# Two cross-attention layers with a routed expert layer and a quantised feed-forward

A Trainium2 kernel in raw Bass, and a series of changes to it. Each change is traced through the code, then its result is given.

The kernel keeps all 64 token tiles in `X` and passes them through cross-attention, a routed expert layer, a second cross-attention and a quantised feed-forward layer. The main blocks give their engines lists of (lag, stage) pairs, and `pipelined` runs each list: in step s a stage with lag L works on tile s - L, and the stages of one step run in list order, with a prologue, a loop and an epilogue in which stages drop out as they pass the last tile. In layer 0 of `attention` the lags `LX, LP, LS, LE, LN, LT, LV, LO` are 1 to 8. The tensor engine writes projections, scores and transposes to PSUM, the vector and scalar engines take them out, and GpSimd subtracts the row maximum and normalises. Within a block, counting semaphores alone order the engines, and most buffers have two slots (`u`) or four (`w`).

## The inputs

The reference program's inputs, by name, type and shape:

~~~text
x: float32 [128, 64, 128]
ctx_1024: float32 [128, 64, 128]
mask_SxS2_ik0: int32 [64, 64]
g_xattn: float32 [2]
g_ffn: float32 [2]
L0_xattn_wq: float32 [128, 128]
L0_xattn_bq: float32 [128]
L0_xattn_wk: float32 [128, 128]
L0_xattn_bk: float32 [128]
L0_xattn_wv: float32 [128, 128]
L0_xattn_bv: float32 [128]
L0_xattn_wo: float32 [128, 128]
L0_xattn_bo: float32 [128]
L0_xattn_time_decay: float32 []
L0_ffn_router_ln_scale: float32 [128]
L0_ffn_router_ln_bias: float32 [128]
L0_ffn_router_w: float32 [8, 128]
L0_ffn_router_b: float32 [8]
L0_ffn_expert_ln_scale: float32 [8, 128]
L0_ffn_expert_ln_bias: float32 [8, 128]
L0_ffn_w1: float32 [8, 512, 128]
L0_ffn_b1: float32 [8, 512]
L0_ffn_w2: float32 [8, 128, 512]
L0_ffn_b2: float32 [8, 128]
L1_xattn_w_q: float32 [128, 1024]
L1_xattn_w_k: float32 [128, 1024]
L1_xattn_w_v: float32 [128, 1024]
L1_xattn_out_w: float32 [128, 1024]
L1_xattn_out_b: float32 [128]
L1_ffn_w1: float32 [512, 128]
L1_ffn_conv_w: float32 [512, 1, 3]
L1_ffn_conv_b: float32 [512]
L1_ffn_w2: float32 [128, 512]
~~~

## The kernel

This version passes the check below. Parts that the changes do not touch are left out, as marked.

~~~python
from contextlib import ExitStack
import numpy as np
import concourse.bass as bass
import concourse.mybir as mybir
F32 = mybir.dt.float32
BF16 = mybir.dt.bfloat16
I32 = mybir.dt.int32
U32 = mybir.dt.uint32
ALU = mybir.AluOpType
ACT = mybir.ActivationFunctionType
AX = mybir.AxisListType
P = 128
B, S, D = 128, 64, 128
T = B * S
NT = T // P
H = 16
HP = H // 2
DK0 = D // H
DK1 = 64
E, F = 8, 512
FM = F // P
G4 = 4
NG = NT // G4
NGR = 2 * NG + E - 1
SLOTS = NGR * G4 * P
EXW = 2 * F + D + FM + 2
ROUND = 1.5 * 2.0 ** 23
def wait(eng, sem, value):
    if isinstance(value, int) and value <= 0:
        return
    eng.wait_ge(sem, value)
def pipelined(eng, n, stages, turns=4):
    depth = max(lag for lag, _ in stages)
    first = 4 + depth
    first += -first % turns
    def step(s, turn, lo, hi):
        for lag, fn in stages:
            if lo <= lag <= hi:
                fn(s - lag, (turn - lag) % 2, (turn - lag) % 4, (turn - lag) % 8)
    for s in range(first):
        step(s, s, 0, s)
    with eng.Fori(first // turns, n // turns) as i:
        for turn in range(turns):
            step(turns * i + turn, turn, 0, depth)
    for s in range(n // turns * turns, n + depth):
        step(s, s, max(0, s - n + 1), depth)
def build(nc, a, out):
    keep = ExitStack()
    with keep:
        def kept(name, shape, dt=F32):
            return keep.enter_context(nc.sbuf_tensor(name, shape, dt))
        X = kept("X", [P, NT, D])
# ... lines 53 to 58 left out
        norm_done = keep.enter_context(nc.semaphore("norm_done"))
        norm_rooted = keep.enter_context(nc.semaphore("norm_rooted"))
        norm_inverted = keep.enter_context(nc.semaphore("norm_inverted"))
        passed = keep.enter_context(nc.semaphore("passed"))
# ... lines 63 to 68 left out
                def _(act):
                    act.wait_ge(norm_inverted, phase + 1)
                    nc.scalar.activation(rstd[:], r[:], ACT.Sqrt).then_inc(norm_rooted, 1)
                @block.vector
                def _(dve):
                    def link(ins):
                        links[0] += 1
                        ins.then_inc(norm_done, 1)
                        dve.wait_ge(norm_done, links[0])
# ... lines 78 to 93 left out
        with ExitStack() as ctx:
            x_in = [ctx.enter_context(nc.semaphore(f"x_in{c}")) for c in range(4)]
            const_in = ctx.enter_context(nc.semaphore("const_in"))
            stats_done = ctx.enter_context(nc.semaphore("stats_done0"))
            gates_done = ctx.enter_context(nc.semaphore("gates_done"))
            block = ctx.enter_context(nc.Block())
            CH = 4
            per = NT // CH
            @block.sync
            def _(sp):
                xt = a["x"].rearrange("(t p) d -> p t d", p=P)
                for c in range(CH):
                    sp.dma_start(X[:, c * per:(c + 1) * per, :], xt[:, c * per:(c + 1) * per, :]).then_inc(x_in[c], 16)
            @block.scalar
            def _(act):
                act.dma_start(ident[:], a["ident"]).then_inc(const_in, 16)
                act.dma_start(gate[:], a["gates"]).then_inc(const_in, 16)
                act.wait_ge(const_in, 32)
                nc.scalar.activation(gate[:], gate[:], ACT.Tanh).then_inc(gates_done, 1)
            @block.vector
            def _(dve):
                for c in range(CH):
                    dve.wait_ge(x_in[c], 16)
                    for t in range(c * per, (c + 1) * per):
                        nc.vector.bn_stats(stats[:, t, :], X[:, t, :]).then_inc(stats_done, 1)
                dve.wait_ge(stats_done, NT)
# ... lines 120 to 124 left out
        with ExitStack() as ctx:
            def held(name, shape, dt=F32):
                return ctx.enter_context(nc.sbuf_tensor(name, shape, dt))
            xs = nc.dram_tensor("rows_in", (SLOTS, D), F32, kind="Internal").ap()
            ys = nc.dram_tensor("rows_out", (SLOTS, D), F32, kind="Internal").ap()
# ... lines 130 to 140 left out
        with ExitStack() as ctx:
            stored = ctx.enter_context(nc.semaphore("stored"))
            block = ctx.enter_context(nc.Block())
            @block.sync
            def _(sp):
                sp.dma_start(out.rearrange("(t p) d -> p t d", p=P), X[:]).then_inc(stored, 16)
                sp.wait_ge(stored, 16)
def attention(nc, a, layer, X, ident, gate, stats, mean, rstd, att=None, weight=None, slot=None, ys=None, passed=None):
    L = f"L{layer}"
    scale = (1.0 / np.sqrt(DK0)) if layer == 0 else 1.0 / np.sqrt(DK1)
    scale = float(np.float32(scale))
    with ExitStack() as ctx:
        def sb(name, shape, dt=F32):
            return ctx.enter_context(nc.sbuf_tensor(f"{L}{name}", shape, dt))
        def sem(name):
            return ctx.enter_context(nc.semaphore(f"{L}{name}"))
        def ps(name, shape):
            return ctx.enter_context(nc.psum_tensor(f"{L}{name}", shape, F32))
# ... lines 159 to 165 left out
        PT = sb("PT", [P, 2, HP, P])
# ... lines 167 to 170 left out
        if layer == 0:
# ... lines 172 to 176 left out
            QT = sb("QT", [P, 2, 4, P])
            KT = sb("KT", [P, 2, 4, P])
            V = sb("V", [P, 2, 2, HP, 32])
            OT = sb("OT", [P, 2, 2, P])
            decay = sb("decay", [P, 1])
        else:
            A, C = att["A"], att["C"]
            HT = sb("HT", [P, 2, H, P])
            V = sb("V", [P, 2, 2, HP, P])
# ... lines 186 to 189 left out
        if layer == 0:
            with ExitStack() as setup:
                w_in = setup.enter_context(nc.semaphore(f"{L}w_in"))
                zeroed = setup.enter_context(nc.semaphore(f"{L}zeroed"))
                made = setup.enter_context(nc.semaphore(f"{L}made"))
                block = setup.enter_context(nc.Block())
                @block.gpsimd
                def _(pool):
                    nc.gpsimd.memset(wo[:], 0.0).then_inc(zeroed, 1)
                    nc.gpsimd.memset(QT[:], 0.0).then_inc(zeroed, 1)
                    nc.gpsimd.memset(V[:], 0.0).then_inc(zeroed, 1)
# ... lines 201 to 222 left out
        names = ([] if layer == 0 else ["sr_ready", "x_one", "x_mid", "x_mid_stats", "st_chain", "inverted", "rooted",
                                        "rstd_ready"]) + ["xn_ready", "xnT_ps", "xnT_ready", "qk_ps", "vp_ps", "h_ps", "h_ready", "q_ready", "k_ready",
                 "v_ready", "scores_ps", "scores_out", "top_ready", "shifted", "exp_ready", "den_ready", "rden_ready",
                 "probs_ready", "PT_ps", "PT_ready", "pv_ps", "OT_ready", "out_ps", "out_taken", "x_new", "x_stats"]
# ... lines 227 to 229 left out
        cv_in = [sem(f"cv_in{u}") for u in range(2)]
        LX, LP, LS, LE, LN, LT, LV, LO = (lag + (0 if layer == 0 else 8) for lag in (1, 2, 3, 4, 5, 6, 7, 8))
        LF, LA, LQ, LM = 0, 3, 4, 5
        LL = LX - 1
        block = ctx.enter_context(nc.Block())
        k_sem, k_per = (s["qk_ps"], 1) if layer == 0 else (s["h_ps"], 4)
        v_per = 1 if layer == 0 else 4
        @block.sync
        def _(sp):
            def load_k(t, u, w, z8):
                wait(sp, k_sem, k_per * (t - 1))
                sp.dma_start(ctxT[:, u, :], a["ctxT"][:, bass.ds(t * P, P)]).then_inc(ctx_in[u], 16)
            def load_v(t, u, w, z8):
                wait(sp, s["vp_ps"], v_per * (t - 1))
                sp.dma_start(ctxV[:, u, :], a["ctxT"][:, bass.ds(t * P, P)]).then_inc(cv_in[u], 16)
            pipelined(sp, NT, [(0, load_k), (LN - LL, load_v)])
        @block.tensor
        def _(pe):
            mm = nc.tensor.matmul
            def turn_x(t, u, w, z8):
                wait(pe, s["xn_ready"], t + 1)
                if layer == 0:
                    wait(pe, s["q_ready"], t - 1)
                wait(pe, s["xnT_ready"], t)
                nc.tensor.transpose(psX[:, 0:P], xn[:, u, :], ident[:]).then_inc(s["xnT_ps"], 1)
            def project_qk(t, u, w, z8):
                wait(pe, ctx_in[u], 8 * (t - u) + 16)
                wait(pe, s["k_ready"], t)
                wait(pe, s["v_ready"], t + LP - LT)
                mm(psY[:, 0, 0:P], wk[:], ctxT[:, u, :], start=True, stop=True)
                newest = t + 1 + LP - LX
                if isinstance(newest, int) and newest > NT:
                    newest = NT
                wait(pe, s["xnT_ready"], newest)
                mm(psX[:, P:2 * P], wq[:], xnT[:, w, :], start=True, stop=True).then_inc(s["qk_ps"], 1)
            def project_v(t, u, w, z8):
                wait(pe, cv_in[u], 8 * (t - u) + 16)
                wait(pe, s["v_ready"], t)
                newest = t + 1 + LT - LP
                if isinstance(newest, int) and newest > NT:
                    newest = NT
                wait(pe, s["k_ready"], newest)
                for b in range(2):
                    for p in range(2):
                        rhs = wv[:].rearrange("i (j p d) -> i p j d", p=2, d=DK0)[:, p, :, :]
                        last = mm(psY[64 * p:64 * p + 64, 0, 256 + 64 * b:320 + 64 * b], ctxV[:, u, 64 * b:64 * b + 64],
                                  rhs, start=True, stop=True)
                last.then_inc(s["vp_ps"], 1)
            def project_h(t, u, w, z8):
                wait(pe, ctx_in[u], 8 * (t - u) + 16)
                for c in range(4):
                    wait(pe, s["h_ready"], 4 * t + c - 1)
                    if c < 2:
                        wait(pe, s["v_ready"], 4 * (t + LP - 1 - LT) + c + 3)
                    for i in range(4):
                        last = mm(psY[:, c % 2, i * P:(i + 1) * P], A[:, 4 * c + i, :], ctxT[:, u, :], start=True, stop=True)
                    last.then_inc(s["h_ps"], 1)
            def project_c(t, u, w, z8):
                wait(pe, cv_in[u], 8 * (t - u) + 16)
                for c in range(4):
                    b, half = c // 2, c % 2
                    wait(pe, s["v_ready"], 4 * t + c - 1)
                    if c < 2:
                        newest = t + LT - LP
                        if isinstance(newest, int) and newest >= NT:
                            newest = NT - 1
# ... lines 296 to 299 left out
                    last.then_inc(s["vp_ps"], 1)
            def scores(t, u, w, z8):
                wait(pe, s["scores_out"], t)
                if layer == 0:
                    wait(pe, s["q_ready"], t + 1)
                    wait(pe, s["k_ready"], t + 1)
                    for g in range(4):
# ... lines 307 to 316 left out
                last.then_inc(s["scores_ps"], 1)
            def turn_probs(t, u, w, z8):
                wait(pe, s["probs_ready"], t + 1)
                wait(pe, s["PT_ready"], t)
                for j in range(HP):
                    last = nc.tensor.transpose(psT[:, j, :], sc[:, w, 2 * j:2 * j + 2, :].rearrange("q h k -> q (h k)"),
                                               ident[:])
                last.then_inc(s["PT_ps"], 1)
            def times_v(t, u, w, z8):
                wait(pe, s["PT_ready"], t + 1)
                wait(pe, s["v_ready"], v_per * (t + 1))
                if layer == 0:
                    wait(pe, s["OT_ready"], t)
                    for j in range(HP):
                        r = 32 * (j % 4)
                        for b in range(2):
                            c = (j // 4) * P + 64 * b
                            last = mm(psO[r:r + 32, c:c + 64], V[:, u, b, j, :], PT[:, u, j, 64 * b:64 * b + 64],
                                      start=True, stop=True)
                else:
                    wait(pe, s["out_taken"], t)
                    for j in range(HP):
                        for b in range(2):
                            last = mm(psO[64 * b:64 * b + 64, 0:D], PT[:, u, j, 64 * b:64 * b + 64],
                                      V[:, u, b, j, :], start=(j == 0), stop=(j == HP - 1))
                last.then_inc(s["pv_ps"], 1)
            def project_out(t, u, w, z8):
                wait(pe, s["OT_ready"], t + 1)
                wait(pe, s["out_taken"], t)
                for jh in range(2):
                    last = mm(psY[:, 1, 0:D], OT[:, u, jh, :], wo[:, jh, :], start=(jh == 0), stop=(jh == 1))
                last.then_inc(s["out_ps"], 1)
            if layer == 0:
                pipelined(pe, NT, [(LX, turn_x), (LS, scores), (LP, project_qk), (LT, turn_probs), (LV, times_v),
                                   (LO, project_out), (LT, project_v)])
            else:
                pipelined(pe, NT, [(LX, turn_x), (LP, project_h), (LS, scores), (LT, project_c), (LT, turn_probs),
                                   (LV, times_v)])
        @block.vector
        def _(dve):
            vec = nc.vector
            def layernorm(t, u, w, z8):
                wait(dve, s["xnT_ps"], t - 1)
                vec.tensor_scalar(xn[:, u, :], X[:, bass.ds(t, 1), :], mean[:, bass.ds(t, 1)], rstd[:, bass.ds(t, 1)],
                                  ALU.subtract, ALU.mult).then_inc(s["xn_ready"], 1)
            def address(t, u, w, z8):
                wait(dve, rows_in[w], 8 * (t - w))
                vec.tensor_copy(sr[:, w:w + 1, :], slot[:, bass.ds(t, 1), :]).then_inc(s["sr_ready"], 1)
            def collect(t, u, w, z8):
                c = bass.ds(t, 1)
                wait(dve, rows_in[w], 8 * (t - w) + 32)
                vec.scalar_tensor_tensor(x1[:, u:u + 1, :], yr[:, w, 0:1, :], weight[:, c, 0], X[:, c, :], ALU.mult,
                                         ALU.add).then_inc(s["x_one"], 1)
                dve.wait_ge(s["x_one"], t + 1)
                vec.scalar_tensor_tensor(X[:, c, :], yr[:, w, 1:2, :], weight[:, c, 1], x1[:, u:u + 1, :], ALU.mult,
                                         ALU.add).then_inc(s["x_mid"], 1)
                dve.wait_ge(s["x_mid"], t + 1)
                vec.bn_stats(stats[:, c, :], X[:, c, :]).then_inc(s["x_mid_stats"], 1)
            CA = 7
            def variances(t, u, w, z8):
                if w != 3:
                    return
                c = bass.ds(t - 3, 4)
                k = [0]
                def link(ins):
                    k[0] += 4
                    ins.then_inc(s["st_chain"], 4)
                    dve.wait_ge(s["st_chain"], CA * (t - 3) + k[0])
# ... lines 385 to 394 left out
            def refine(t, u, w, z8):
# ... lines 396 to 399 left out
                def link(ins):
                    k[0] += 4
                    ins.then_inc(s["rstd_ready"], 4)
                    dve.wait_ge(s["rstd_ready"], 4 * (t - 3) + k[0])
                wait(dve, s["rooted"], t + 1)
                link(vec.tensor_tensor(q[:], root[:], root[:], ALU.mult))
                link(vec.scalar_tensor_tensor(q[:], q[:], -0.5, v[:], ALU.mult, ALU.mult))
                link(vec.tensor_scalar(q[:], q[:], 1.5, None, ALU.add))
                link(vec.tensor_tensor(rstd[:, c], root[:], q[:], ALU.mult))
            def take_k(t, u, w, z8):
                wait(dve, s["qk_ps"], t + 1)
                wait(dve, s["scores_ps"], t - 1)
                k_in = psY[:, 0, 0:P].unsqueeze(1).broadcast_to([P, 4, P])
                pick = one_of_4[:].unsqueeze(2).broadcast_to([P, 4, P])
                vec.scalar_tensor_tensor(KT[:, u, :, :], k_in, bk[:, 0:1], pick, ALU.add, ALU.mult).then_inc(s["k_ready"], 1)
            def take_v(t, u, w, z8):
                wait(dve, s["vp_ps"], t + 1)
                wait(dve, s["pv_ps"], t - 1)
                for p in range(2):
                    r = slice(64 * p, 64 * p + 64)
                    src = psY[r, 0, 256:384].rearrange("k (b j d) -> k b j d", b=2, d=DK0)
                    add = bv[r, :].rearrange("k (j p d) -> k p j d", p=2, d=DK0)[:, p, :, :]
                    for b in range(2):
                        last = vec.tensor_tensor(V[r, u, b, :, DK0 * p:DK0 * p + DK0], src[:, b, :, :], add, ALU.add)
                last.then_inc(s["v_ready"], 1)
            def add_bias(t, u, w, z8):
                wait(dve, s["scores_ps"], t + 1)
                wait(dve, s["PT_ps"], t - 3)
                vec.tensor_tensor(sc[:, w, :, :], psS[:], bias[:].unsqueeze(1).broadcast_to([P, H, S]),
                                  ALU.add).then_inc(s["scores_out"], 1)
                dve.wait_ge(s["scores_out"], t + 1)
                vec.tensor_reduce(top[:, u, :], sc[:, w, :, :], AX.X, ALU.max).then_inc(s["top_ready"], 1)
            def sums(t, u, w, z8):
                wait(dve, s["exp_ready"], t + 1)
                vec.tensor_reduce(den[:, u, :], sc[:, w, :, :], AX.X, ALU.add).then_inc(s["den_ready"], 1)
                dve.wait_ge(s["den_ready"], t + 1)
                wait(dve, s["probs_ready"], t - 1)
                vec.reciprocal(rden[:, u, :], den[:, u, :]).then_inc(s["rden_ready"], 1)
            def residual(t, u, w, z8):
                wait(dve, s["out_ps"] if layer == 0 else s["pv_ps"], t + 1)
                src = psY[:, 1, 0:D] if layer == 0 else psO[:, 0:D]
                vec.tensor_tensor(o1[:, u, :], src, bo[:], ALU.add).then_inc(s["out_taken"], 1)
                dve.wait_ge(s["out_taken"], t + 1)
                vec.tensor_tensor(X[:, bass.ds(t, 1), :], X[:, bass.ds(t, 1), :], o1[:, u:u + 1, :],
                                  ALU.add).then_inc(s["x_new"], 1)
                dve.wait_ge(s["x_new"], t + 1)
                vec.bn_stats(stats[:, bass.ds(t, 1), :], X[:, bass.ds(t, 1), :]).then_inc(s["x_stats"], 1)
            if layer == 0:
                stages = [(0, layernorm), (LV, take_v), (LO + 1, residual), (LN, sums), (LS, add_bias), (LP, take_k)]
            else:
                stages = [(LM, refine), (LL, layernorm), (LF, address), (LA, collect), (LA, variances),
                          (LV + 1, residual), (LN, sums), (LS, add_bias)]
            pipelined(dve, NT, stages)
            dve.wait_ge(s["x_stats"], NT)
        @block.gpsimd
        def _(pool):
            def wide(v):
                return v.unsqueeze(2).broadcast_to([P, H, S])
            def shift(t, u, w, z8):
                wait(pool, s["top_ready"], t + 1)
                nc.gpsimd.tensor_tensor(sc[:, w, :, :], sc[:, w, :, :], wide(top[:, u, :]),
                                        ALU.subtract).then_inc(s["shifted"], 1)
            def normalise(t, u, w, z8):
                wait(pool, s["rden_ready"], t + 1)
                nc.gpsimd.tensor_tensor(sc[:, w, :, :], sc[:, w, :, :], wide(rden[:, u, :]),
                                        ALU.mult).then_inc(s["probs_ready"], 1)
            def fetch(t, u, w, z8):
                wait(pool, s["sr_ready"], t + 1)
                wait(pool, s["x_mid"], t - 3)
                pool.sem_inc(passed, 1)
                for k in range(2):
                    nc.gpsimd.indirect_dma_start(yr[:, w, k, :], None, ys,
                                                 bass.IndirectOffsetOnAxis(ap=sr[:, w, k:k + 1].bitcast(U32), axis=0)
                                                 ).then_inc(rows_in[w], 16)
            pipelined(pool, NT, [(LN, normalise), (LS, shift)] + ([] if layer == 0 else [(LF, fetch)]))
        @block.scalar
        def _(act):
            def take_xT(t, u, w, z8):
                wait(act, s["xnT_ps"], t + 1)
                wait(act, s["qk_ps"] if layer == 0 else s["scores_ps"], t - 3)
                nc.scalar.activation(xnT[:, w, :], psX[:, 0:P], ACT.Copy).then_inc(s["xnT_ready"], 1)
            def take_q(t, u, w, z8):
                wait(act, s["qk_ps"], t + 1)
                wait(act, s["scores_ps"], t - 1)
                for g in range(4):
                    r = slice(32 * g, 32 * g + 32)
                    last = nc.scalar.activation(QT[r, u, g, :], psX[r, P:2 * P], ACT.Identity, bias=bq[r, 0:1])
                last.then_inc(s["q_ready"], 1)
            def take_h(t, u, w, z8):
                wait(act, s["scores_ps"], t - 1)
                for c in range(4):
                    wait(act, s["h_ps"], 4 * t + c + 1)
                    nc.scalar.activation(HT[:, u, 4 * c:4 * c + 4, :], psY[:, c % 2, :].rearrange("f (h k) -> f h k", h=4),
                                         ACT.Copy).then_inc(s["h_ready"], 1)
            def take_c(t, u, w, z8):
                wait(act, s["pv_ps"], t - 1)
                for c in range(4):
                    wait(act, s["vp_ps"], 4 * t + c + 1)
                    nc.scalar.activation(V[:, u, c // 2, 4 * (c % 2):4 * (c % 2) + 4, :],
                                         psY[:, c % 2, :].rearrange("f (h k) -> f h k", h=4), ACT.Copy).then_inc(s["v_ready"], 1)
            def exps(t, u, w, z8):
                wait(act, s["shifted"], t + 1)
                nc.scalar.activation(sc[:, w, :, :], sc[:, w, :, :], ACT.Exp, scale=scale).then_inc(s["exp_ready"], 1)
            def take_probs(t, u, w, z8):
                wait(act, s["PT_ps"], t + 1)
                wait(act, s["pv_ps"], t - 1)
                nc.scalar.activation(PT[:, u, :, :], psT[:], ACT.Copy).then_inc(s["PT_ready"], 1)
            def take_o(t, u, w, z8):
                wait(act, s["pv_ps"], t + 1)
                wait(act, s["out_ps"], t - 1)
                nc.scalar.activation(OT[:, u, :, :], psO[:, 0:2 * P].rearrange("r (j q) -> r j q", j=2),
                                     ACT.Copy).then_inc(s["OT_ready"], 1)
            if layer == 0:
                pipelined(act, NT, [(LE, exps), (LX, take_xT), (LP, take_q), (LT, take_probs), (LV, take_o)])
            else:
                def roots(t, u, w, z8):
                    if w != 3:
                        return
                    wait(act, s["inverted"], t + 1)
                    wait(act, s["rstd_ready"], 4 * (t - 3))
                    nc.scalar.activation(root[:], r[:], ACT.Sqrt).then_inc(s["rooted"], 4)
                pipelined(act, NT, [(LP, take_h), (LX, take_xT), (LE, exps), (LT, take_c), (LT, take_probs), (LQ, roots)])
def router(nc, a, X, ident, gate, mean, rstd, weight, slot, owner, xs):
    with ExitStack() as ctx:
        def sb(name, shape, dt=F32):
            return ctx.enter_context(nc.sbuf_tensor(f"R{name}", shape, dt))
        def sem(name):
            return ctx.enter_context(nc.semaphore(f"R{name}"))
        rln = sb("rln", [P, 2])
        rw = sb("rw", [P, 2, E])
        rb = sb("rb", [P, P])
        rbias = sb("rbias", [P, E])
        rank = sb("rank", [P, E])
        group_no = sb("group_no", [P, NGR])
        before = sb("before", [P, P])
        ones = sb("ones", [P, P])
        zero = sb("zero", [P, G4 * D])
        logits = sb("logits", [P, NT, E])
        first = sb("first", [P, NT, E])
        other = sb("other", [P, NT, E])
        both = sb("both", [P, NT, E])
        upto = [sb(f"upto{i}", [P, NT, E]) for i in range(2)]
# ... lines 542 to 550 left out
        psr = ctx.enter_context(nc.psum_tensor("Rpsr", [P, 512], F32))
        psx = ctx.enter_context(nc.psum_tensor("Rpsx", [P, 2, G4, P], F32))
        psl = ctx.enter_context(nc.psum_tensor("Rpsl", [P, 2, 512], F32))
        psn = ctx.enter_context(nc.psum_tensor("Rpsn", [P, 2, NT * E], F32))
# ... lines 555 to 568 left out
        def _(pool):
            nc.gpsimd.memset(zero[:], 0.0).then_inc(s["zero_ready"], 1)
            nc.gpsimd.memset(ones[:], 1.0).then_inc(s["zero_ready"], 1)
        @block.tensor
        def _(pe):
# ... lines 574 to 577 left out
            def turn(t, u, w, z8):
                wait(pe, s["xn_ready"], t + 1)
                wait(pe, s["xT_ready"], t - 1)
                for i in range(G4):
                    last = nc.tensor.transpose(psx[:, u, i, :], xn[:, u, i, :], ident[:])
                last.then_inc(s["xT_ps"], 1)
            def logit(t, u, w, z8):
                wait(pe, s["xT_ready"], t + 1)
                wait(pe, s["l_ready"], t - 1)
                for i in range(G4):
                    last = mm(psl[:, u, i * E:(i + 1) * E], xT[:, u, i, :], rw[:, 1, :], start=True, stop=True)
                last.then_inc(s["l_ps"], 1)
            pipelined(pe, NG, [(1, turn), (2, logit)])
            pe.wait_ge(s["zero_ready"], 2)
            pe.wait_ge(s["both_ready"], 1)
# ... lines 593 to 595 left out
        def _(act):
            def take(t, u, w, z8):
                wait(act, s["xT_ps"], t + 1)
                wait(act, s["l_ps"], t - 1)
                nc.scalar.activation(xT[:, u, :, :], psx[:, u, :, :], ACT.Copy).then_inc(s["xT_ready"], 1)
            pipelined(act, NG, [(0, take)])
            act.wait_ge(s["exp_in"], 1)
            nc.scalar.activation(logits[:], logits[:], ACT.Exp).then_inc(s["exp_out"], 1)
        @block.vector
        def _(dve):
# ... lines 606 to 612 left out
            def norm(t, u, w, z8):
                wait(dve, s["xT_ps"], t - 1)
                for i in range(G4):
                    c = bass.ds(t * G4 + i, 1)
                    last = vec.tensor_scalar(xn[:, u, i:i + 1, :], X[:, c, :], mean[:, c], rstd[:, c], ALU.subtract, ALU.mult)
                last.then_inc(s["xn_ready"], 1)
            def take(t, u, w, z8):
                wait(dve, s["l_ps"], t + 1)
                vec.tensor_tensor(logits[:, bass.ds(t * G4, G4), :], psl[:, u, 0:G4 * E].rearrange("p (i e) -> p i e", e=E),
                                  rbias[:].unsqueeze(1).broadcast_to([P, G4, E]), ALU.add).then_inc(s["l_ready"], 1)
            pipelined(dve, NG, [(0, norm), (3, take)])
            dve.wait_ge(s["l_ready"], NG)
            n = [0]
            def link(ins):
                n[0] += 1
                ins.then_inc(s["step"], 1)
                dve.wait_ge(s["step"], n[0])
            def wide(v):
                return v.unsqueeze(2).broadcast_to([P, NT, E])
# ... lines 632 to 694 left out
def scatter_tokens(nc, a, X, gate, mean, rstd, slot, xs, passed, att, ffn):
    scale = float(np.float32(1.0 / np.sqrt(DK1)))
    with ExitStack() as ctx:
        def sb(name, shape, dt=F32):
            return ctx.enter_context(nc.sbuf_tensor(f"S{name}", shape, dt))
        def sem(name):
            return ctx.enter_context(nc.semaphore(f"S{name}"))
        xr = sb("xr", [P, 4, D])
        sr = sb("sr", [P, 4, 2], I32)
        W = [sb(f"W{i}", [P, HP, P]) for i in range(4)]
# ... lines 705 to 711 left out
        pw = [ctx.enter_context(nc.psum_tensor(f"Spw{i}", [P, 2, 4, P], F32)) for i in range(2)]
        psw = ctx.enter_context(nc.psum_tensor("Spsw", [P, 512], F32))
# ... lines 714 to 718 left out
        def _(sp):
            for i, name in enumerate(("wkT1", "wqT1", "wvT1", "woT1")):
                sp.dma_start(W[i][:], a[name].rearrange("(j p) f -> p j f", p=P)).then_inc(w_in, 16)
            for dst, name in ((maski, "mask"), (bo, "bo1"), (W1, "f1T"), (W2, "f2T"), (taps, "taps"), (cb, "conv_b")):
                sp.dma_start(dst[:], a[name]).then_inc(f_in, 16)
# ... lines 724 to 751 left out
        def _(dve):
            vec = nc.vector
            def norm(t, u, w, z8):
                wait(dve, out[w], 8 * (t - w))
                c = bass.ds(t, 1)
                vec.tensor_copy(sr[:, w:w + 1, :], slot[:, c, :])
                vec.tensor_scalar(xr[:, w:w + 1, :], X[:, c, :], mean[:, c], rstd[:, c], ALU.subtract,
                                  ALU.mult).then_inc(ready, 1)
            pipelined(dve, NT, [(0, norm)])
            n = [0]
            def link(ins):
                n[0] += 1
                ins.then_inc(step, 1)
                dve.wait_ge(step, n[0])
# ... lines 766 to 782 left out
        def _(pool):
            def write(t, u, w, z8):
                wait(pool, ready, t + 1)
                pool.sem_inc(passed, 1)
                for k in range(2):
                    nc.gpsimd.indirect_dma_start(xs, bass.IndirectOffsetOnAxis(ap=sr[:, w, k:k + 1].bitcast(U32), axis=0),
                                                 xr[:, w, :], None).then_inc(out[w], 16)
            pipelined(pool, NT, [(0, write)])
            for w in range(4):
                pool.wait_ge(out[w], 8 * NT)
def expert_groups(nc, a, ident, owner, xs, ys, passed):
    with ExitStack() as ctx:
        def sb(name, shape, dt=F32):
            return ctx.enter_context(nc.sbuf_tensor(f"G{name}", shape, dt))
        def sem(name):
            return ctx.enter_context(nc.semaphore(f"G{name}"))
        W = G4 * P
# ... lines 800 to 804 left out
        psX = ctx.enter_context(nc.psum_tensor("GpsX", [P, W], F32))
        psH = ctx.enter_context(nc.psum_tensor("GpsH", [P, FM, W], F32))
        psY = ctx.enter_context(nc.psum_tensor("GpsY", [P, 2, G4, D], F32))
# ... lines 808 to 816 left out
        def _(sp):
            def load(t, u, w, z8):
                wait(sp, s["y_ready"], t - 3)
                e = sp.value_load(owner[0:1, bass.ds(t, 1)], min_val=0, max_val=E - 1)
                sp.dma_start(wx[:, w:w + 1, :], a["experts"][bass.ds(e, 1), :, :].rearrange("e p f -> p e f")).then_inc(w_in[w], 16)
                sp.dma_start(xg[:, w:w + 1, :, :].rearrange("p o i d -> p o (i d)"),
                             rows_in[bass.ds(t, 1), :, :].rearrange("g p f -> p g f")).then_inc(x_in[w], 16)
            pipelined(sp, NGR, [(0, load)])
        @block.tensor
        def _(pe):
            mm = nc.tensor.matmul
            def turn(t, u, w, z8):
                wait(pe, x_in[w], 4 * (t - w) + 16)
                wait(pe, s["xT_ready"], t)
                for i in range(G4):
                    last = nc.tensor.transpose(psX[:, i * P:(i + 1) * P], xg[:, w, i, :], ident[:])
                last.then_inc(s["x_ps"], 1)
            def hidden(t, u, w, z8):
                wait(pe, s["xT_ready"], t + 1)
                wait(pe, w_in[w], 4 * (t - w) + 16)
                for m in range(FM):
                    wait(pe, s["h_ready"], FM * (t - 1) + m + 1)
                    mm(psH[:, m, :], wx[:, w, m * P:(m + 1) * P], xT[:, u, :], start=True, stop=True).then_inc(s["h_ps"], 1)
            def project(t, u, w, z8):
# ... lines 841 to 846 left out
                last.then_inc(s["y_ps"], 1)
            pipelined(pe, NGR, [(0, turn), (1, hidden), (2, project)])
        @block.scalar
        def _(act):
            def gelu(t, u, w, z8):
                wait(act, s["y_ps"], t - 1)
                for m in range(FM):
                    wait(act, s["h_ps"], FM * t + m + 1)
                    nc.scalar.activation(hT[:, u, m, :], psH[:, m, :], ACT.Gelu,
                                         bias=wx[:, w, ob1 + m:ob1 + m + 1]).then_inc(s["h_ready"], 1)
            pipelined(act, NGR, [(0, gelu)])
        @block.vector
        def _(dve):
            def take_x(t, u, w, z8):
                wait(dve, s["x_ps"], t + 1)
                wait(dve, w_in[w], 4 * (t - w) + 16)
                wait(dve, s["h_ps"], FM * (t - 1))
                nc.vector.tensor_scalar(xT[:, u, :], psX[:], wx[:, w, oln:oln + 1], wx[:, w, oln + 1:oln + 2], ALU.mult,
                                        ALU.add).then_inc(s["xT_ready"], 1)
            def take_y(t, u, w, z8):
                wait(dve, s["y_ps"], t + 1)
                wait(dve, y_out[u], 8 * (t - u))
                nc.vector.tensor_tensor(yg[:, u, :, :], psY[:, u, :, :],
                                        wx[:, w, ob2:ob2 + D].unsqueeze(1).broadcast_to([P, G4, D]),
                                        ALU.add).then_inc(s["y_ready"], 1)
            pipelined(dve, NGR, [(0, take_x), (2, take_y)])
        @block.gpsimd
        def _(pool):
            def store(t, u, w, z8):
                wait(pool, s["y_ready"], t + 1)
                pool.sem_inc(passed, 1)
                pool.dma_start(rows_out[bass.ds(t, 1), :, :].rearrange("g p f -> p g f"),
                               yg[:, u:u + 1, :, :].rearrange("p o i d -> p o (i d)")).then_inc(y_out[u], 16)
            pipelined(pool, NGR, [(0, store)])
            for u in range(2):
                pool.wait_ge(y_out[u], 16 * ((NGR + 1 - u) // 2))
def quantised_ffn(nc, a, X, ident, ffn, mean, rstd):
    with ExitStack() as ctx:
        def sb(name, shape, dt=F32):
            return ctx.enter_context(nc.sbuf_tensor(f"F{name}", shape, dt))
        def sem(name):
            return ctx.enter_context(nc.semaphore(f"F{name}"))
        W1, W2q, taps, cb, wmean = ffn["W1"], ffn["W2"], ffn["taps"], ffn["bias"], ffn["scale"]
        W = G4 * P
# ... lines 891 to 905 left out
        psX = ctx.enter_context(nc.psum_tensor("FpsX", [P, G4, P], F32))
        psH = ctx.enter_context(nc.psum_tensor("FpsH", [P, 2, W], F32))
        psT = ctx.enter_context(nc.psum_tensor("FpsT", [P, 2, F], F32))
        psB = ctx.enter_context(nc.psum_tensor("FpsB", [P, 2, W], F32))
        psO = ctx.enter_context(nc.psum_tensor("FpsO", [P, D], F32))
        s = {n: sem(n) for n in ["xn_ready", "chain", "xq_ready", "x_ps", "xT_ready", "h_ps", "c_act", "c_1", "conv", "silu",
                                 "t_ps", "am_done", "chain2", "chain3", "scl_ready", "z_out", "b_ps", "q_out", "q_ready",
                                 "o_ps", "x_new", "consts"]}
        block = ctx.enter_context(nc.Block())
        LX, LH, LC, LT, LR, LB, LK, LO = 4, 5, 6, 10, 11, 16, 17, 21
        @block.tensor
        def _(pe):
            mm = nc.tensor.matmul
            def turn_x(t, u, w, z8):
                if w:
                    return
# ... lines 922 to 926 left out
            def hidden(t, u, w, z8):
                wait(pe, s["xT_ready"], t - w + 4)
                wait(pe, s["conv"], t - 1)
                mm(psH[:, u, :], W1[:, w * P:(w + 1) * P], xqT[:, z8 // 4, :], start=True, stop=True).then_inc(s["h_ps"], 1)
            def turn_h(t, u, w, z8):
                wait(pe, s["silu"], t - w + 4)
                wait(pe, s["z_out"], t - 1)
                for m in range(FM):
                    last = nc.tensor.transpose(psT[:, u, m * P:(m + 1) * P], hs[:, z8 // 4, m, w * P:(w + 1) * P], ident[:])
                last.then_inc(s["t_ps"], 1)
            def turn_back(t, u, w, z8):
                wait(pe, s["z_out"], t - w + 4)
                wait(pe, s["q_out"], t - 1)
                for i in range(G4):
                    last = nc.tensor.transpose(psB[:, u, i * P:(i + 1) * P], z[:, z8 // 4, i, w * P:(w + 1) * P], ident[:])
                last.then_inc(s["b_ps"], 1)
            def project(t, u, w, z8):
                wait(pe, s["q_ready"], t - w + 4)
                wait(pe, s["x_new"], t)
                for m in range(FM):
                    last = mm(psO[:], qT[:, z8 // 4, m, w * P:(w + 1) * P], W2q[:, m, :], start=(m == 0), stop=(m == FM - 1))
                last.then_inc(s["o_ps"], 1)
            pipelined(pe, NT, [(LX, turn_x), (LH, hidden), (LT, turn_h), (LB, turn_back), (LO, project)], turns=8)
        @block.scalar
        def _(act):
            wait(act, s["consts"], 1)
            def take_xT(t, u, w, z8):
                if w:
                    return
                wait(act, s["x_ps"], t + 4)
                wait(act, s["h_ps"], t - 4)
                nc.scalar.activation(xqT[:, z8 // 4, :], psX[:].rearrange("d i p -> d (i p)"), ACT.Copy).then_inc(s["xT_ready"], 4)
            def centre(t, u, w, z8):
                wait(act, s["h_ps"], t + 1)
                wait(act, s["silu"], t - 3)
                nc.scalar.activation(hc[:, w, :], psH[:, u, :], ACT.Identity, bias=cb[:, w:w + 1],
                                     scale=taps[:, w, 1:2]).then_inc(s["c_act"], 1)
            def silu(t, u, w, z8):
                wait(act, s["t_ps"], t - w - 4)
                wait(act, s["conv"], t + 1)
                nc.scalar.activation(hs[:, z8 // 4, w, :], hc[:, w, :], ACT.Silu).then_inc(s["silu"], 1)
            def rounding(t, u, w, z8):
                wait(act, s["scl_ready"], t + 1)
                wait(act, s["b_ps"], t - w - 4)
                nc.scalar.activation(z[:, z8 // 4, w, :], psT[:, u, :], ACT.Identity, bias=nround[:, 0:1],
                                     scale=scl2[:, z8:z8 + 1]).then_inc(s["z_out"], 1)
            def take_q(t, u, w, z8):
                wait(act, s["b_ps"], t + 1)
                wait(act, s["o_ps"], t - w - 4)
                nc.scalar.activation(qT[:, z8 // 4, w, :], psB[:, u, :], ACT.Identity, bias=nround[:, 1:2]).then_inc(s["q_out"], 1)
            pipelined(act, NT, [(LX, take_xT), (LH, centre), (LC, silu), (LR, rounding), (LB, take_q)], turns=8)
        @block.vector
        def _(dve):
# ... lines 980 to 982 left out
            CH = 5
# ... lines 984 to 994 left out
                def link(ins):
                    k[0] += 4
                    ins.then_inc(s["chain"], 4)
                    dve.wait_ge(s["chain"], CH * t + k[0])
# ... lines 999 to 1027 left out
            def clip(t, u, w, z8):
                wait(dve, s["q_out"], t + 1)
                vec.tensor_scalar(qT[:, z8 // 4, w, :], qT[:, z8 // 4, w, :], 127.0, -128.0, ALU.min,
                                  ALU.max).then_inc(s["q_ready"], 1)
            def residual(t, u, w, z8):
                dve.wait_ge(s["chain3"], t + 1)
                wait(dve, s["o_ps"], t + 1)
                xi = X[:, bass.ds(t, 1), :]
                vec.scalar_tensor_tensor(xi, psO[:].unsqueeze(1), inv2[:, bass.ds(t, 1)], xi, ALU.mult, ALU.add).then_inc(s["x_new"], 1)
            pipelined(dve, NT, [(0, quantise), (LH, convolve), (LT, scales), (LK, clip), (LO, residual)], turns=8)
            dve.wait_ge(s["x_new"], NT)
def kernel(x, ctx_1024, mask_SxS2_ik0, g_xattn, g_ffn, L0_xattn_wq, L0_xattn_bq, L0_xattn_wk, L0_xattn_bk, L0_xattn_wv,
# ... lines 1040 to 1046 left out
    def rows(v):
        return np.broadcast_to(n(v).reshape(1, -1), (P, n(v).size))
# ... lines 1049 to 1075 left out
    for name, v in ins.items():
        v = np.ascontiguousarray(v)
        arrays[f"in_{name}"] = v
        aps[name] = nc.dram_tensor(f"in_{name}", v.shape, mybir.dt.from_np(v.dtype), kind="ExternalInput").ap()
    out = nc.dram_tensor("out_0", (T, D), F32, kind="ExternalOutput").ap()
# ... lines 1081 to 1084 left out
~~~

## The check

Each version is built for the chip and then run in the instruction-level simulator with its race detector on. The run must end, and the outputs must be finite and agree with the reference within bounds. A version can fail by a data race (a PSUM bank conflict among them), a semaphore race, a deadlock, NaN or inf, wrong values, a read of memory that it has not written, or a refusal by the build. The simulator fills memory that was never written with NaN and refuses most reads of bytes that still belong to an earlier tile.

## Change 1, to the kernel above

~~~diff
--- before.py
+++ after.py
@@ -255,6 +255,7 @@
             def project_qk(t, u, w, z8):
                 wait(pe, ctx_in[u], 8 * (t - u) + 16)
                 wait(pe, s["k_ready"], t)
+                wait(pe, s["q_ready"], t)
                 wait(pe, s["v_ready"], t + LP - LT)
                 mm(psY[:, 0, 0:P], wk[:], ctxT[:, u, :], start=True, stop=True)
                 newest = t + 1 + LP - LX
@@ -347,7 +348,7 @@
                     last = mm(psY[:, 1, 0:D], OT[:, u, jh, :], wo[:, jh, :], start=(jh == 0), stop=(jh == 1))
                 last.then_inc(s["out_ps"], 1)
             if layer == 0:
-                pipelined(pe, NT, [(LX, turn_x), (LS, scores), (LP, project_qk), (LT, turn_probs), (LV, times_v),
+                pipelined(pe, NT, [(LX, turn_x), (LP, project_qk), (LS, scores), (LT, turn_probs), (LV, times_v),
                                    (LO, project_out), (LT, project_v)])
             else:
                 pipelined(pe, NT, [(LX, turn_x), (LP, project_h), (LS, scores), (LT, project_c), (LT, turn_probs),
@@ -445,7 +446,7 @@
                 dve.wait_ge(s["x_new"], t + 1)
                 vec.bn_stats(stats[:, bass.ds(t, 1), :], X[:, bass.ds(t, 1), :]).then_inc(s["x_stats"], 1)
             if layer == 0:
-                stages = [(0, layernorm), (LV, take_v), (LO + 1, residual), (LN, sums), (LS, add_bias), (LP, take_k)]
+                stages = [(0, layernorm), (LP, take_k), (LO + 1, residual), (LN, sums), (LS, add_bias), (LT, take_v)]
             else:
                 stages = [(LM, refine), (LL, layernorm), (LF, address), (LA, collect), (LA, variances),
                           (LV + 1, residual), (LN, sums), (LS, add_bias)]
@@ -510,7 +511,7 @@
                 nc.scalar.activation(OT[:, u, :, :], psO[:, 0:2 * P].rearrange("r (j q) -> r j q", j=2),
                                      ACT.Copy).then_inc(s["OT_ready"], 1)
             if layer == 0:
-                pipelined(act, NT, [(LE, exps), (LX, take_xT), (LP, take_q), (LT, take_probs), (LV, take_o)])
+                pipelined(act, NT, [(LX, take_xT), (LP, take_q), (LE, exps), (LT, take_probs), (LV, take_o)])
             else:
                 def roots(t, u, w, z8):
                     if w != 3:
~~~

In layer 0, project_qk moves ahead of scores and gains a q_ready wait, take_k moves up, take_v runs last at lag LT, and exps follows take_q. Two things are to be checked: whether every wait between project_v, take_v, project_qk and take_k can be met under the new orders, and whether take_q has read psX[:, P:2 * P] before project_qk rewrites it, for every tile.

Tensor step s runs turn_x(s-1), project_qk(s-2), scores(s-3) and, last, project_v(s-6). project_qk(s-2) waits for `k_ready` and `q_ready` at s-2, posted in step s-1, for `v_ready` at s-6, the post of take_v(s-7) that ends vector step s-1, and for `xnT_ready` at s, from take_xT(s-1), which opens scalar step s after turn_x(s-1). take_k(s-2) waits for that project_qk. project_out(s-8) waits for residual(s-9), right behind take_k(s-2). project_v(s-6) waits for `v_ready` at s-6 and `k_ready` at s-1, from take_k(s-2). take_v(s-6) stands behind add_bias(s-3), which needs scores(s-3), ahead of project_v on the tensor engine. exps(s-4) needs shift(s-4) of step s-1. Each wait leads to an earlier step or to earlier work in this one, so no circle closes. The same waits keep bank 0 of `psY` safe: project_qk(t) follows take_k(t-1) and take_v(t-5), and project_v(t) follows take_v(t-1) and take_k(t+4), or take_k(63) at the end.

take_q posts `q_ready` once per tile, on its fourth activation. project_qk(t) asks for t posts itself, so take_q(t-1) has read `psX[:, P:2 * P]`. At t = 63, where no turn_x(64) exists, it still demands 63 posts, those of tiles 0 to 62. The write follows the read for every tile.

Verdict: it passes the check.

Result: the version passed the check.

## Change 2, on top of change 1

~~~diff
--- before.py
+++ after.py
@@ -348,7 +348,7 @@
                     last = mm(psY[:, 1, 0:D], OT[:, u, jh, :], wo[:, jh, :], start=(jh == 0), stop=(jh == 1))
                 last.then_inc(s["out_ps"], 1)
             if layer == 0:
-                pipelined(pe, NT, [(LX, turn_x), (LP, project_qk), (LS, scores), (LT, turn_probs), (LV, times_v),
+                pipelined(pe, NT, [(LX, turn_x), (LS, scores), (LP, project_qk), (LT, turn_probs), (LV, times_v),
                                    (LO, project_out), (LT, project_v)])
             else:
                 pipelined(pe, NT, [(LX, turn_x), (LP, project_h), (LS, scores), (LT, project_c), (LT, turn_probs),
@@ -428,28 +428,34 @@
                 wait(dve, s["PT_ps"], t - 3)
                 vec.tensor_tensor(sc[:, w, :, :], psS[:], bias[:].unsqueeze(1).broadcast_to([P, H, S]),
                                   ALU.add).then_inc(s["scores_out"], 1)
+            def tops(t, u, w, z8):
                 dve.wait_ge(s["scores_out"], t + 1)
                 vec.tensor_reduce(top[:, u, :], sc[:, w, :, :], AX.X, ALU.max).then_inc(s["top_ready"], 1)
             def sums(t, u, w, z8):
                 wait(dve, s["exp_ready"], t + 1)
                 vec.tensor_reduce(den[:, u, :], sc[:, w, :, :], AX.X, ALU.add).then_inc(s["den_ready"], 1)
+            def invert(t, u, w, z8):
                 dve.wait_ge(s["den_ready"], t + 1)
                 wait(dve, s["probs_ready"], t - 1)
                 vec.reciprocal(rden[:, u, :], den[:, u, :]).then_inc(s["rden_ready"], 1)
-            def residual(t, u, w, z8):
+            def take_out(t, u, w, z8):
                 wait(dve, s["out_ps"] if layer == 0 else s["pv_ps"], t + 1)
                 src = psY[:, 1, 0:D] if layer == 0 else psO[:, 0:D]
                 vec.tensor_tensor(o1[:, u, :], src, bo[:], ALU.add).then_inc(s["out_taken"], 1)
+            def add_x(t, u, w, z8):
                 dve.wait_ge(s["out_taken"], t + 1)
                 vec.tensor_tensor(X[:, bass.ds(t, 1), :], X[:, bass.ds(t, 1), :], o1[:, u:u + 1, :],
                                   ALU.add).then_inc(s["x_new"], 1)
+            def new_stats(t, u, w, z8):
                 dve.wait_ge(s["x_new"], t + 1)
                 vec.bn_stats(stats[:, bass.ds(t, 1), :], X[:, bass.ds(t, 1), :]).then_inc(s["x_stats"], 1)
             if layer == 0:
-                stages = [(0, layernorm), (LP, take_k), (LO + 1, residual), (LN, sums), (LS, add_bias), (LT, take_v)]
+                stages = [(0, layernorm), (LO + 1, take_out), (LP, take_k), (LO + 1, add_x), (LN, sums), (LO + 1, new_stats),
+                          (LN, invert), (LS, add_bias), (LT, take_v), (LS, tops)]
             else:
                 stages = [(LM, refine), (LL, layernorm), (LF, address), (LA, collect), (LA, variances),
-                          (LV + 1, residual), (LN, sums), (LS, add_bias)]
+                          (LV + 1, take_out), (LN, sums), (LV + 1, add_x), (LN, invert), (LV + 1, new_stats),
+                          (LS, add_bias), (LS, tops)]
             pipelined(dve, NT, stages)
             dve.wait_ge(s["x_stats"], NT)
         @block.gpsimd
~~~

Layer 0's tensor order puts scores back before project_qk, and the vector stages add_bias, sums and residual are split into single-instruction stages interleaved with others, in both layers. Two things are to be checked: whether top, den, rden and o1 are each written and read in the right order across the split stages, and whether tops, placed after take_v, leaves every wait satisfiable.

Each split stage keeps its wait: add_x(t) on `out_taken`, invert(t) on `den_ready`, tops(t) on `scores_out`, all at t+1. Slots return after two tiles. For `o1`, new_stats(t) waits for `x_new` at t+1, so add_x(t) is finished before take_out(t+2). For `den`, normalise(t-2) waits for invert(t-2) ahead of shift(t) on the pool queue, and sums(t) follows exps(t), which follows shift(t). For `rden`, invert(t) waits for `probs_ready` at t-1. For `top`, sums(t-2) runs earlier in the step of tops(t) and has waited for exps(t-2), hence shift(t-2). Layer 1 has the same lag difference of 2 and the same relative order, so all four buffers are safe.

In layer 0, take_v(s-6) waits for project_v(s-6), the end of tensor step s. That step needs normalise(s-6), take_probs(s-7) and take_o(s-8) of step s-1, which reach back only to tops(s-5). It also needs take_out(s-9) and take_k(s-2), ahead of take_v, and take_xT(s-1), first in scalar step s. scores(s-3) needs only posts of step s-1. Nothing there needs tops(s-3), so every wait is satisfiable.

Verdict: it passes the check.

Result: the version passed the check.

## Change 3, to the kernel above

~~~diff
--- before.py
+++ after.py
@@ -255,6 +255,7 @@
             def project_qk(t, u, w, z8):
                 wait(pe, ctx_in[u], 8 * (t - u) + 16)
                 wait(pe, s["k_ready"], t)
+                wait(pe, s["q_ready"], t)
                 wait(pe, s["v_ready"], t + LP - LT)
                 mm(psY[:, 0, 0:P], wk[:], ctxT[:, u, :], start=True, stop=True)
                 newest = t + 1 + LP - LX
@@ -445,7 +446,7 @@
                 dve.wait_ge(s["x_new"], t + 1)
                 vec.bn_stats(stats[:, bass.ds(t, 1), :], X[:, bass.ds(t, 1), :]).then_inc(s["x_stats"], 1)
             if layer == 0:
-                stages = [(0, layernorm), (LV, take_v), (LO + 1, residual), (LN, sums), (LS, add_bias), (LP, take_k)]
+                stages = [(0, layernorm), (LP, take_k), (LO + 1, residual), (LN, sums), (LS, add_bias), (LT, take_v)]
             else:
                 stages = [(LM, refine), (LL, layernorm), (LF, address), (LA, collect), (LA, variances),
                           (LV + 1, residual), (LN, sums), (LS, add_bias)]
~~~

In layer 0, project_qk gains a wait on q_ready, and the vector engine runs take_k second in each step and take_v last, at lag LT instead of LV. Two things are to be checked: whether take_k's early wait on qk_ps can be met while scores still precedes project_qk, and whether psY bank 0 is never written by project_qk or project_v while take_v or take_k reads it.

take_k(s-2) asks for `qk_ps` at s-1, posted by project_qk(s-2), third in tensor step s. Ahead of it scores(s-3) needs add_bias(s-4), take_q(s-3) and take_k(s-3), all of step s-1. project_qk(s-2) needs those last two again, plus `v_ready` at s-6 and `xnT_ready` at s. The first comes from take_v(s-7), which lag `LT` places at the end of vector step s-1; its project_v(s-7) needs take_k(s-3), and the project_out(s-9) before that needs residual(s-10), both earlier in that vector step. The second comes from take_xT(s-1) behind exps(s-4), which needs shift(s-4) and add_bias(s-4) of step s-1. So take_k(s-2) waits for nothing behind it.

On bank 0 of `psY` the tensor engine alternates project_v(t-5), project_qk(t). project_qk(t) asks for `k_ready` at t and `v_ready` at t-4, so take_k(t-1) and take_v(t-5) have read. project_v(t) asks for `v_ready` at t, covering take_v(t-1), and `k_ready` at t+5, covering take_k(t+4), the reader of that step's project_qk. Once project_qk has ended, the clamp to 64 covers take_k(63). No write meets a read.

Verdict: it passes the check.

Result: the version passed the check.

## Change 4, on top of change 3

~~~diff
--- before.py
+++ after.py
@@ -255,7 +255,6 @@
             def project_qk(t, u, w, z8):
                 wait(pe, ctx_in[u], 8 * (t - u) + 16)
                 wait(pe, s["k_ready"], t)
-                wait(pe, s["q_ready"], t)
                 wait(pe, s["v_ready"], t + LP - LT)
                 mm(psY[:, 0, 0:P], wk[:], ctxT[:, u, :], start=True, stop=True)
                 newest = t + 1 + LP - LX
~~~

The wait on q_ready is removed from project_qk, while the tensor engine's order keeps scores ahead of project_qk. Two things are to be checked: whether the q_ready waits in turn_x and scores order take_q's read of psX[:, P:2 * P] before project_qk's next write while the loop runs, and whether they still do so in the final steps, where turn_x no longer runs.

take_q(t-1) reads `psX[:, P:2 * P]` and makes the t-th post of `q_ready`. The next writer is project_qk(t), in tensor step t+2. That step starts with turn_x(t+1), whose `wait(pe, s["q_ready"], t - 1)` comes to t for this tile. Next is scores(t-1), whose `wait(pe, s["q_ready"], t + 1)` also comes to t. project_qk(t) stands behind both, and the Trainium skill's page on TensorE states that matmuls start in program order. Its write therefore starts after the read in every step of the loop.

In the final steps `pipelined` calls `step(s, s, max(0, s - n + 1), depth)`. Step 64 has lower bound 1 and still runs turn_x(63). Step 65 has lower bound 2, so turn_x at lag 1 drops out, while scores(62) at lag 3 and project_qk(63) at lag 2 both run, in that order. scores(62) asks for 63 posts, those of tiles 0 to 62. take_q(62) can make the last of them, since it needs project_qk(62) and scores(60), of steps 64 and 63. Step 66 no longer runs project_qk. The `scores` wait alone orders the last tile.

Verdict: it passes the check.

Result: the version passed the check.

## Change 5, on top of change 2

~~~diff
--- before.py
+++ after.py
@@ -348,7 +348,7 @@
                     last = mm(psY[:, 1, 0:D], OT[:, u, jh, :], wo[:, jh, :], start=(jh == 0), stop=(jh == 1))
                 last.then_inc(s["out_ps"], 1)
             if layer == 0:
-                pipelined(pe, NT, [(LX, turn_x), (LS, scores), (LP, project_qk), (LT, turn_probs), (LV, times_v),
+                pipelined(pe, NT, [(LX, turn_x), (LP, project_qk), (LS, scores), (LT, turn_probs), (LV, times_v),
                                    (LO, project_out), (LT, project_v)])
             else:
                 pipelined(pe, NT, [(LX, turn_x), (LP, project_h), (LS, scores), (LT, project_c), (LT, turn_probs),
@@ -517,7 +517,7 @@
                 nc.scalar.activation(OT[:, u, :, :], psO[:, 0:2 * P].rearrange("r (j q) -> r j q", j=2),
                                      ACT.Copy).then_inc(s["OT_ready"], 1)
             if layer == 0:
-                pipelined(act, NT, [(LX, take_xT), (LP, take_q), (LE, exps), (LT, take_probs), (LV, take_o)])
+                pipelined(act, NT, [(LE, exps), (LX, take_xT), (LP, take_q), (LT, take_probs), (LV, take_o)])
             else:
                 def roots(t, u, w, z8):
                     if w != 3:
~~~

In layer 0 the tensor engine runs project_qk before scores again, and the scalar engine runs exps before take_xT and take_q. Two things are to be checked: whether take_xT, now behind exps and so behind tops and shift, can always deliver the xnT_ready that project_qk awaits, and whether project_qk's write to psX[:, P:2 * P] follows take_q's read of the previous tile throughout.

project_qk(s-2) asks for `xnT_ready` at s, the post of take_xT(s-1), which now follows exps(s-4) in scalar step s. exps(s-4) needs shift(s-4), behind normalise(s-6) in pool step s-1. Those two need tops(s-4) and invert(s-6), both of vector step s-1. tops(s-4) follows take_v(s-7), which needs project_v(s-7), the last stage of tensor step s-1. That step in turn needs take_out(s-10) and take_k(s-3), ahead of take_v(s-7), and take_xT(s-2), behind exps(s-5), which reaches back to tops(s-5) of vector step s-2. take_xT(s-1) also needs turn_x(s-1), just ahead of project_qk(s-2). The chain only goes back in time, so the wait is met.

take_q(t-1) reads `psX[:, P:2 * P]`, and its last activation makes the t-th post of `q_ready`. project_qk(t) contains `wait(pe, s["q_ready"], t)`, so it writes after that post whatever the scalar order is. At t = 63 it demands 63 posts without help from turn_x or scores. take_q(t-1) itself waits for project_qk(t-1) and scores(t-3), both of earlier tensor steps, so the post comes and the write follows the read.

Verdict: it passes the check.

Result: the version passed the check.

## Change 6, on top of change 1

~~~diff
--- before.py
+++ after.py
@@ -255,7 +255,6 @@
             def project_qk(t, u, w, z8):
                 wait(pe, ctx_in[u], 8 * (t - u) + 16)
                 wait(pe, s["k_ready"], t)
-                wait(pe, s["q_ready"], t)
                 wait(pe, s["v_ready"], t + LP - LT)
                 mm(psY[:, 0, 0:P], wk[:], ctxT[:, u, :], start=True, stop=True)
                 newest = t + 1 + LP - LX
~~~

The wait on q_ready is removed from project_qk, which the tensor engine runs after turn_x and before scores. Two things are to be checked: whether the remaining waits order take_q's read of psX[:, P:2 * P] before project_qk's next write for every tile, the last included, and whether turn_x's write to psX[:, 0:P] never meets a read of that bank by take_q.

project_qk(t) rewrites `psX[:, P:2 * P]` in tensor step t+2, and take_q(t-1) reads the earlier contents. In that step turn_x(t+1) comes first and asks for `q_ready` at t, so t up to 62 is covered. For t = 63, step 65 has no turn_x(64). turn_x(63) and scores(61) asked for 62 posts, which reach take_q(61) only; scores(62), which asks for 63, comes after project_qk.

The remaining waits of project_qk(63) are `ctx_in[1]` at 512, `k_ready` at 63, `v_ready` at 59 and `xnT_ready` clamped to 64. load_k(63), take_k(62) and take_v(58) wait for tensor counts, not for take_q(62). The 64th `xnT_ready` post is take_xT(63)'s, and scalar step 64 runs take_xT(63) before take_q(62). All waits can pass while take_q(62) still reads.

turn_x(t) itself is safe: it asks for `q_ready` at t-1, and the newest tile in `psX[:, P:2 * P]` at that moment is t-2. The last project_qk is not: its write and take_q(62)'s read of the same PSUM bank are unordered, and on the chip such an overlap is a bank collision.

Verdict: it fails with a data race.

Result: the version failed with a data race.

~~~text
PsumBankConflict: PSUM bank conflict (core 0): PE WRITE(L0psX) and the earlier Activation READ(L0psX) both use PSUM bank 0, partitions 0-31, and nothing orders them: the earlier instruction is Activation instruction #492 and engine PE is only synchronized with Activation instructions through #491. Two engines may not access one 2048-byte PSUM bank within the same 32-partition quadrant at the same time, reads included and whether or not their bytes overlap (here partitions 0-31 on Activation and 0-127 on PE): the bank is one single-ported RAM per partition and the hardware does not arbitrate. On trn2 the NEFF runs to completion and NRT reports TRAINIUM_NC_ERROR_TYPE_PSUM_COLLISION (NRT_EXEC_COMPLETED_WITH_ERR, code 1004), a colliding read can return corrupted data and a colliding Activation or DVE write is mostly dropped; measured for every pairing of a PE write, an Activation read or write and a DVE read or write in one block, clean across quadrants and across banks. Order the two with a semaphore wait, or put them on different banks. (neuron-cc's scheduler fences such pairs, in a pass concourse does not run; Tile serializes the accesses to each PSUM bank.)
[cut]
~~~
